# Four-layer graph network stack over 32 dense graphs in float32

A Trainium2 kernel in Tile, and a series of changes to it. Each change is traced through the code, then its result is given.

The kernel runs `program(b)` for 32 graphs of 512 nodes and width 128, and alternates two lanes stage by stage at each `yield`. TensorE does the transposes, the linear layers and the aggregations over `a` and `aT` into eight one-bank PSUM slots under the tag `ps`; ScalarE and VectorE empty the banks, and GpSimd takes the inverse square roots. Weights and biases stay in `const`, while `sb` gives every tag a fixed number of slots per lane, with `x_` and `a_` double-buffered so that `load(b + LANES)` runs ahead. The framework derives all semaphores from tile accesses, and a slot passes to its next tile only when every access of the earlier one is done. The Trainium skill (SBUF — State Buffer) puts the usable space at about 208 KiB per partition, and all slots of `const` and `sb` are reserved within it together.

## The inputs

The reference program's inputs, by name, type and shape:

~~~text
x: float32 [32, 512, 128]
adj: float32 [32, 512, 512]
L0_gnn_W: float32 [128, 128]
L0_gnn_b: float32 [128]
L1_gnn_W_in: float32 [128, 128]
L1_gnn_b_in: float32 [128]
L1_gnn_W_out: float32 [128, 128]
L1_gnn_b_out: float32 [128]
L1_gnn_W_node: float32 [128, 128]
L1_gnn_b_node: float32 [128]
L1_gnn_W_upd: float32 [128, 384]
L1_gnn_b_upd: float32 [128]
L2_gnn_ws0: float32 [128, 128]
L2_gnn_bs0: float32 [128]
L2_gnn_wd0: float32 [128, 128]
L2_gnn_bd0: float32 [128]
L2_gnn_wn0: float32 [128, 128]
L2_gnn_bn0: float32 [128]
L2_gnn_wu0: float32 [384, 128]
L2_gnn_bu0: float32 [128]
L2_gnn_ws1: float32 [128, 128]
L2_gnn_bs1: float32 [128]
L2_gnn_wd1: float32 [128, 128]
L2_gnn_bd1: float32 [128]
L2_gnn_wn1: float32 [128, 128]
L2_gnn_bn1: float32 [128]
L2_gnn_wu1: float32 [384, 128]
L2_gnn_bu1: float32 [128]
L2_gnn_ws2: float32 [256, 128]
L2_gnn_bs2: float32 [128]
L2_gnn_wd2: float32 [256, 128]
L2_gnn_bd2: float32 [128]
L2_gnn_wn2: float32 [256, 128]
L2_gnn_bn2: float32 [128]
L2_gnn_wu2: float32 [384, 128]
L2_gnn_bu2: float32 [128]
L2_gnn_ws3: float32 [384, 128]
L2_gnn_bs3: float32 [128]
L2_gnn_wd3: float32 [384, 128]
L2_gnn_bd3: float32 [128]
L2_gnn_wn3: float32 [384, 128]
L2_gnn_bn3: float32 [128]
L2_gnn_wu3: float32 [384, 128]
L2_gnn_bu3: float32 [128]
L3_gnn_W_msg: float32 [128, 128]
L3_gnn_b_msg: float32 [128]
L3_gnn_W_ih: float32 [384, 128]
L3_gnn_b_ih: float32 [384]
L3_gnn_W_hh: float32 [384, 128]
L3_gnn_b_hh: float32 [384]
~~~

## The kernel

This version passes the check below.

~~~python
from contextlib import ExitStack
import numpy as np
import concourse.bacc as bacc
import concourse.bass as bass
import concourse.tile as tile
from concourse import mybir
from concourse._compat import with_exitstack
from concourse.bass_utils import run_bass_kernel_spmd
from concourse.masks import make_identity
F32 = mybir.dt.float32
AF = mybir.ActivationFunctionType
ALU = mybir.AluOpType
AX = mybir.AxisListType
P = 128
B, N, D = 32, 512, 128
NC = N // P
LN_EPS = 1e-5
NORM_EPS = 1e-12
L2_CHUNKS = (1, 1, 2, 3)
LANES = 2
W_L0 = 0
W_L1_IO = W_L0 + D
W_L1_NODE = W_L1_IO + 2 * D
W_L1_UPD = W_L1_NODE + D
W_L2 = []
_at = W_L1_UPD + 3 * D
for _k in L2_CHUNKS:
    _sd, _n, _u = _at, _at + _k * 2 * D, _at + _k * 3 * D
    W_L2.append((_sd, _n, _u))
    _at = _u + 3 * D
W_L3_MSG = _at
W_L3_IH = W_L3_MSG + D
W_L3_HH = W_L3_IH + 3 * D
W_COLS = W_L3_HH + 3 * D
C_L0, C_L1_NODE, C_L1_UPD, C_L2, C_L3_IH, C_L3_HH = 0, 1, 2, 3, 11, 14
C_COLS = 17
R_L1_IO, R_L2, R_L3_MSG = 0, 2 * D, 10 * D
R_COLS = 11 * D
@with_exitstack
def gnn_stack(
    ctx: ExitStack,
    tc: tile.TileContext,
    x: bass.AP,
    adj: bass.AP,
    w: bass.AP,
    bcol: bass.AP,
    brow: bass.AP,
    out: bass.AP,
):
    nc = tc.nc
    const = ctx.enter_context(tc.tile_pool(name="const", bufs=1))
    sb = ctx.enter_context(tc.tile_pool(name="sb", bufs=1))
    psum = ctx.enter_context(tc.tile_pool(name="psum", bufs=8, space=bass.MemoryType.PSUM))
    loaded = {}
    def load(b):
        lane = b % LANES
        xt = sb.tile([P, NC, D], F32, name=f"x{b}", tag=f"x_{lane}", bufs=2)
        nc.sync.dma_start(xt, x[b].rearrange("(c p) d -> p c d", p=P))
        a = sb.tile([P, NC, N], F32, name=f"a{b}", tag=f"a_{lane}", bufs=2)
        nc.sync.dma_start(a, adj[b].rearrange("(c p) n -> p c n", p=P))
        loaded[b] = xt, a
    load(0)
    w_sb = const.tile([P, W_COLS], F32, name="w_sb")
    c_sb = const.tile([P, C_COLS], F32, name="c_sb")
    r_sb = const.tile([P, R_COLS], F32, name="r_sb")
    nc.scalar.dma_start(c_sb, bcol)
    nc.scalar.dma_start(w_sb[:, :W_L2[0][0]], w[:, :W_L2[0][0]])
    nc.scalar.dma_start(r_sb, bass.AP(tensor=brow.tensor, offset=brow.offset, ap=[[0, P], [1, R_COLS]]))
    load(1)
    nc.scalar.dma_start(w_sb[:, W_L2[0][0]:W_L2[2][0]], w[:, W_L2[0][0]:W_L2[2][0]])
    nc.scalar.dma_start(w_sb[:, W_L2[2][0]:], w[:, W_L2[2][0]:])
    ident = const.tile([P, P], F32, name="ident")
    make_identity(nc, ident)
    neg_half = const.tile([P, 3 * NC], F32, name="neg_half")
    nc.gpsimd.memset(neg_half, -0.5)
    half_rz = const.tile([P, 2], F32, name="half_rz")
    nc.vector.tensor_add(half_rz, c_sb[:, C_L3_IH:C_L3_IH + 2], c_sb[:, C_L3_HH:C_L3_HH + 2])
    nc.vector.tensor_scalar_mul(half_rz, half_rz, 0.5)
    def wt(col, n=D):
        return w_sb[:, col:col + n]
    def bc(col):
        return c_sb[:, col:col + 1]
    def program(b):
        lane = b % LANES
        def t(name, shape=(P, N), bufs=1):
            return sb.tile(list(shape), F32, name=f"{name}_{b}", tag=f"{name}_{lane}", bufs=bufs)
        def bank(name):
            return psum.tile([P, N], F32, name=f"ps_{name}_{b}", tag="ps")
        def inv_sqrt(dst, src, n):
            nc.gpsimd.tensor_tensor(dst, src, neg_half[:, :n], op=ALU.pow)
        xt, a = loaded.pop(b)
        if b + LANES < B:
            load(b + LANES)
        def normed(xin):
            st = t("bn", (P, NC, nc.vector.BN_STATS_DIM), 2)
            mv = t("mv", (P, NC, nc.vector.BN_AGGR_DIM), 2)
            for c in range(NC):
                nc.vector.bn_stats(st[:, c, :], xin[:, c, :])
            for c in range(NC):
                nc.vector.bn_aggr(mv[:, c, :], st[:, c, :])
            rs = t("rs", (P, 2, NC), 2)
            nc.vector.tensor_scalar_add(rs[:, 0, :], mv[:, :, 1], LN_EPS)
            inv_sqrt(rs[:, 1, :], rs[:, 0, :], NC)
            xh = t("xh", (P, NC, D), 2)
            for c in range(NC):
                nc.vector.tensor_scalar(xh[:, c, :], xin[:, c, :], mv[:, c, 0:1], rs[:, 1, c:c + 1],
                                        op0=ALU.subtract, op1=ALU.mult)
            return xh
        def transposed(src):
            ps = bank("t")
            for c in range(NC):
                nc.tensor.transpose(ps[:, c * P:(c + 1) * P], src[:, c * P:(c + 1) * P], ident)
            return ps
        def hidden_t(xin, tag):
            xh = normed(xin)
            yield
            ps = transposed(xh.rearrange("p c d -> p (c d)"))
            hT = t(tag)
            nc.scalar.activation(hT, ps, AF.Relu)
            return hT
        def residual(xin, yT, last=False):
            ps = transposed(yT)
            xo = t("x_out" if last else "x_res", (P, NC, D), 1 if last else 2)
            nc.vector.tensor_add(xo.rearrange("p c d -> p (c d)"), xin.rearrange("p c d -> p (c d)"), ps)
            return xo
        def linear_t(ps, weights, rhs):
            for k, (wk, rk) in enumerate(zip(weights, rhs, strict=True)):
                nc.tensor.matmul(ps, wk, rk, start=(k == 0), stop=(k == len(rhs) - 1))
        def aggregate(ps, feats, m, stop=True):
            for c in range(NC):
                nc.tensor.matmul(ps, feats[:, c, :], m[:, c, :], start=(c == 0), stop=(stop and c == NC - 1))
        def paired_rows(tag, nodes, wcols, rcol):
            sd = t(tag, (P, NC, 2 * D))
            for h in range(NC // 2):
                ps = bank("sd")
                for j in range(2):
                    c = 2 * h + j
                    for k, nk in enumerate(nodes):
                        nc.tensor.matmul(ps[:, j * 2 * D:(j + 1) * 2 * D], nk[:, c * P:(c + 1) * P],
                                         wt(wcols + k * 2 * D, 2 * D), start=(k == 0),
                                         stop=(k == len(nodes) - 1))
                nc.vector.tensor_add(sd[:, 2 * h:2 * h + 2, :], ps.rearrange("p (j v) -> p j v", j=2),
                                     r_sb[:, None, rcol:rcol + 2 * D].to_broadcast([P, 2, 2 * D]))
            return sd
        def elu_tail(dst, z, m, e):
            nc.scalar.activation(e, m, AF.Exp)
            nc.vector.scalar_tensor_tensor(dst, e, -1.0, z, op0=ALU.add, op1=ALU.max)
        stat = t("stat", (P, 3 * NC), 2)
        nc.vector.tensor_reduce(stat[:, 0:NC], a, AX.X, ALU.add)
        xh = normed(xt)
        yield
        aT = t("aT", (P, NC, N))
        for j in range(NC):
            ps = bank("aT")
            for i in range(NC):
                nc.tensor.transpose(ps[:, i * P:(i + 1) * P], a[:, i, j * P:(j + 1) * P], ident)
            (nc.vector.tensor_copy if j % 2 else nc.scalar.copy)(aT[:, j, :], ps)
        sq = t("z")
        for c in range(NC):
            nc.scalar.activation(sq, a[:, c, :], AF.Square, accum_out=stat[:, NC + c:NC + c + 1])
        for c in range(NC):
            nc.scalar.activation(sq, aT[:, c, :], AF.Square, accum_out=stat[:, 2 * NC + c:2 * NC + c + 1])
        clear = t("clear", (P, 3 * NC), 2)
        nc.vector.tensor_scalar_add(clear[:, :NC], stat[:, :NC], 1.0)
        nc.vector.tensor_scalar_max(clear[:, NC:], stat[:, NC:], NORM_EPS * NORM_EPS)
        inv = t("inv", (P, 3 * NC), 2)
        inv_sqrt(inv, clear, 3 * NC)
        yield
        rows = t("rows", (P, 3, N))
        for s in range(3):
            ps = bank("rows")
            for c in range(NC):
                k = s * NC + c
                nc.tensor.transpose(ps[:, c * P:(c + 1) * P], inv[:, k:k + 1].to_broadcast([P, P]), ident)
            nc.scalar.copy(rows[:, s, :], ps)
        yield
        hr = t("hr", (P, NC, D))
        for c in range(NC):
            nc.vector.tensor_scalar(hr[:, c, :], xh[:, c, :], 0.0, inv[:, c:c + 1], op0=ALU.max, op1=ALU.mult)
        ps = bank("agg")
        aggregate(ps, hr, aT, stop=False)
        for c in range(NC):
            nc.tensor.matmul(ps[:, c * P:(c + 1) * P], hr[:, c, :], ident, start=False, stop=(c == NC - 1))
        agg = t("agg_a", bufs=2)
        nc.vector.tensor_mul(agg, ps, rows[:, 0, :])
        yield
        ps = bank("lin")
        linear_t(ps, [wt(W_L0)], [agg])
        z = t("z")
        nc.scalar.activation(z, ps, AF.Identity, bias=bc(C_L0))
        yT = t("yT", bufs=2)
        nc.vector.scalar_tensor_tensor(yT, z, 0.01, z, op0=ALU.mult, op1=ALU.max)
        yield
        xr = residual(xt, yT)
        yield
        hT = yield from hidden_t(xr, "hT")
        yield
        io = paired_rows("sd", [hT], W_L1_IO, R_L1_IO)
        ps = bank("node")
        linear_t(ps, [wt(W_L1_NODE)], [hT])
        zn, mn, en, node = t("zn"), t("mn"), t("en"), t("self")
        nc.scalar.activation(zn, ps, AF.Identity, bias=bc(C_L1_NODE))
        nc.vector.tensor_scalar_min(mn, zn, 0.0)
        elu_tail(node, zn, mn, en)
        rep = t("rep", (P, NC, 2 * D))
        nc.vector.tensor_scalar_min(rep, io, 0.0)
        elu_tail(rep, io, rep, rep)
        yield
        ps = bank("agg")
        aggregate(ps, rep[:, :, :D], aT)
        agg_in = t("agg_a", bufs=2)
        nc.scalar.copy(agg_in, ps)
        ps = bank("agg")
        aggregate(ps, rep[:, :, D:], a)
        agg_out = t("agg_b", bufs=2)
        nc.vector.tensor_copy(agg_out, ps)
        yield
        ps = bank("upd")
        linear_t(ps, [wt(W_L1_UPD + k * D) for k in range(3)], [agg_in, node, agg_out])
        yT = t("yT", bufs=2)
        nc.scalar.activation(yT, ps, AF.Tanh, bias=bc(C_L1_UPD))
        yield
        xr = residual(xr, yT)
        yield
        nodes = yield from hidden_t(xr, "f0")
        yield
        stashed = [nodes]
        f = [nodes]
        for i, (wsd, wn, wu) in enumerate(W_L2):
            sd = paired_rows("sd", f, wsd, R_L2 + i * 2 * D)
            ps = bank("self")
            linear_t(ps, [wt(wn + k * D) for k in range(len(f))], f)
            self_rep = t("self")
            nc.scalar.activation(self_rep, ps, AF.Identity, bias=bc(C_L2 + 2 * i))
            yield
            ps = bank("agg")
            aggregate(ps, sd[:, :, :D], aT)
            src = t("agg_a", bufs=2)
            nc.vector.tensor_mul(src, ps, rows[:, 1, :])
            ps = bank("agg")
            aggregate(ps, sd[:, :, D:], a)
            dst = t("agg_b", bufs=2)
            nc.vector.tensor_mul(dst, ps, rows[:, 2, :])
            yield
            ps = bank("upd")
            linear_t(ps, [wt(wu + k * D) for k in range(3)], [src, self_rep, dst])
            y = t("yT", bufs=2) if i == 3 else t(f"f{i + 1}")
            nc.scalar.activation(y, ps, AF.Tanh, bias=bc(C_L2 + 2 * i + 1))
            yield
            stashed.append(y)
            f = {0: [y], 1: [y, stashed[1]], 2: [y, stashed[1], stashed[0]], 3: [y]}[i]
        xr = residual(xr, f[0])
        yield
        hT = yield from hidden_t(xr, "hT")
        yield
        ps = bank("msg")
        for c in range(NC):
            nc.tensor.matmul(ps[:, c * P:(c + 1) * P], hT[:, c * P:(c + 1) * P], wt(W_L3_MSG),
                             start=True, stop=True)
        msg = t("hr", (P, NC, D))
        nc.vector.tensor_add(msg, ps.rearrange("p (c v) -> p c v", c=NC),
                             r_sb[:, None, R_L3_MSG:R_L3_MSG + D].to_broadcast([P, NC, D]))
        ps_hn = bank("hn")
        linear_t(ps_hn, [wt(W_L3_HH + 2 * D)], [hT])
        hn = t("zn")
        nc.scalar.activation(hn, ps_hn, AF.Identity, bias=bc(C_L3_HH + 2))
        yield
        ps = bank("agg")
        aggregate(ps, msg, aT)
        mT = t("agg_a", bufs=2)
        nc.scalar.activation(mT, ps, AF.Tanh)
        yield
        gates = []
        for g in range(2):
            ps = bank("gate")
            linear_t(ps, [wt(W_L3_HH + g * D), wt(W_L3_IH + g * D)], [hT, mT])
            tg = t(("mn", "en")[g])
            nc.scalar.activation(tg, ps, AF.Tanh, bias=half_rz[:, g:g + 1], scale=0.5)
            gates.append(tg)
        ps = bank("in")
        linear_t(ps, [wt(W_L3_IH + 2 * D)], [mT])
        u = t("z")
        nc.vector.scalar_tensor_tensor(u, gates[0], 1.0, hn, op0=ALU.add, op1=ALU.mult)
        nc.vector.scalar_tensor_tensor(u, u, 0.5, ps, op0=ALU.mult, op1=ALU.add)
        n = t("self")
        nc.scalar.activation(n, u, AF.Tanh, bias=bc(C_L3_IH + 2))
        dl = t("agg_b", bufs=2)
        nc.vector.tensor_sub(dl, hT, n)
        nc.vector.scalar_tensor_tensor(dl, gates[1], 1.0, dl, op0=ALU.add, op1=ALU.mult)
        yT = t("yT", bufs=2)
        nc.vector.scalar_tensor_tensor(yT, dl, 0.5, n, op0=ALU.mult, op1=ALU.add)
        yield
        xo = residual(xr, yT, last=True)
        nc.sync.dma_start(out[b].rearrange("(c p) d -> p c d", p=P), xo)
    for first in range(0, B, LANES):
        running = [program(b) for b in range(first, first + LANES)]
        while running:
            for r in list(running):
                try:
                    next(r)
                except StopIteration:
                    running.remove(r)
def kernel(**inputs):
    g = {k: np.asarray(v) for k, v in inputs.items()}
    def rows(m):
        return [m[k:k + P] for k in range(0, m.shape[0], P)]
    w = [g["L0_gnn_W"], g["L1_gnn_W_in"].T, g["L1_gnn_W_out"].T, g["L1_gnn_W_node"].T]
    w += rows(g["L1_gnn_W_upd"].T)
    for i in range(4):
        for s, d in zip(rows(g[f"L2_gnn_ws{i}"]), rows(g[f"L2_gnn_wd{i}"])):
            w += [s, d]
        w += rows(g[f"L2_gnn_wn{i}"]) + rows(g[f"L2_gnn_wu{i}"])
    w += [g["L3_gnn_W_msg"].T, g["L3_gnn_W_ih"].T, g["L3_gnn_W_hh"].T]
    cols = [g["L0_gnn_b"], g["L1_gnn_b_node"], g["L1_gnn_b_upd"]]
    line = [g["L1_gnn_b_in"], g["L1_gnn_b_out"]]
    for i in range(4):
        cols += [g[f"L2_gnn_bn{i}"], g[f"L2_gnn_bu{i}"]]
        line += [g[f"L2_gnn_bs{i}"], g[f"L2_gnn_bd{i}"]]
    cols += list(g["L3_gnn_b_ih"].reshape(3, D)) + list(g["L3_gnn_b_hh"].reshape(3, D))
    line += [g["L3_gnn_b_msg"]]
    arrays = {
        "x": np.ascontiguousarray(g["x"]),
        "adj": np.ascontiguousarray(g["adj"]),
        "w": np.ascontiguousarray(np.concatenate(w, axis=1)),
        "bcol": np.ascontiguousarray(np.stack(cols, axis=1)),
        "brow": np.ascontiguousarray(np.concatenate(line)),
    }
    nc = bacc.Bacc("TRN2", target_bir_lowering=False, num_devices=1)
    args = [nc.dram_tensor(f"in_{k}", v.shape, F32, kind="ExternalInput").ap() for k, v in arrays.items()]
    args.append(nc.dram_tensor("out", (B, N, D), F32, kind="ExternalOutput").ap())
    with tile.TileContext(nc) as tc:
        gnn_stack(tc, *args)
    r = run_bass_kernel_spmd(nc, [{f"in_{k}": v for k, v in arrays.items()}], core_ids=[0])
    return r.results[0]["out"]
~~~

## The check

Each version is built for the chip and then run in the instruction-level simulator with its race detector on. The run must end, and the outputs must be finite and agree with the reference within bounds. A version can fail by a data race (a PSUM bank conflict among them), a semaphore race, a deadlock, NaN or inf, wrong values, a read of memory that it has not written, or a refusal by the build. The simulator fills memory that was never written with NaN and refuses most reads of bytes that still belong to an earlier tile. Tile gives a tile its slot at its first write; tiles of one tag take their slots in the order in which the code first writes them, while other ready work may be reordered; a deadlock over slots is found when the kernel is built.

## Change 1, to the kernel above

~~~diff
--- before.py
+++ after.py
@@ -120,7 +120,7 @@
             return hT
         def residual(xin, yT, last=False):
             ps = transposed(yT)
-            xo = t("x_out" if last else "x_res", (P, NC, D), 1 if last else 2)
+            xo = t("x_out" if last else "x_res", (P, NC, D), 2)
             nc.vector.tensor_add(xo.rearrange("p c d -> p (c d)"), xin.rearrange("p c d -> p (c d)"), ps)
             return xo
         def linear_t(ps, weights, rhs):
@@ -202,9 +202,10 @@
         nc.scalar.activation(zn, ps, AF.Identity, bias=bc(C_L1_NODE))
         nc.vector.tensor_scalar_min(mn, zn, 0.0)
         elu_tail(node, zn, mn, en)
+        m = t("m_io", (P, NC, 2 * D))
+        nc.vector.tensor_scalar_min(m, io, 0.0)
         rep = t("rep", (P, NC, 2 * D))
-        nc.vector.tensor_scalar_min(rep, io, 0.0)
-        elu_tail(rep, io, rep, rep)
+        elu_tail(rep, io, m, m)
         yield
         ps = bank("agg")
         aggregate(ps, rep[:, :, :D], aT)
~~~

The change gives `x_out` two buffers per lane and puts the clipped copy of `io` in a new tile `m` under tag `m_io`, so `rep` is written only by the last step of `elu_tail`. Two things are to be checked: whether all the slots of `const` and `sb` fit together in an SBUF partition, and whether `elu_tail(rep, io, m, m)` reads `io` unclipped and `m` before and after `Exp` as intended.

`const` holds `w_sb` with 6016 columns (23.5 KiB), `r_sb` with 1408 (5.5 KiB) and `ident` (0.5 KiB), so 29.5 KiB before its small tiles. Of 208 KiB usable, at most 178.5 KiB remains for `sb`.

In KiB, one lane reserves 16 for `a_`, 8 for `aT`, 6 for `rows`, 24 for the doubled `x_`, `xh`, `x_res`, `agg_a`, `agg_b` and `yT`, 8 for `sd` and `rep`, and 22 for the eleven single tags `hT`, `f0` to `f3`, `z`, `hr`, `zn`, `mn`, `en` and `self`. `x_out` now takes 4, and `m_io`, with 1024 floats, takes 4 more. That is 92 a lane and 184 for both, before any statistics tile. The pool `sb` cannot be placed, so the build ends there.

In `elu_tail`, `Exp` reads the clipped `m` and overwrites it in place. Then `scalar_tensor_tensor` takes the larger of `m - 1` and the untouched `io` into `rep`. The arithmetic is right, but it never runs.

Verdict: the build refuses it.

Result: the version was refused by the build.

~~~text
ValueError: Not enough space for pool "sb" with 185.375 kb per partition, max_allocated=0 in MemoryType.SB. There was 178.15625 kb per partition left
  Pool allocated at kernel.py:52
  line 333, in kernel: gnn_stack(tc, *args)
~~~

## Change 2, to the kernel above

~~~diff
--- before.py
+++ after.py
@@ -120,7 +120,7 @@
             return hT
         def residual(xin, yT, last=False):
             ps = transposed(yT)
-            xo = t("x_out" if last else "x_res", (P, NC, D), 1 if last else 2)
+            xo = t("x_out" if last else "x_res", (P, NC, D), 2)
             nc.vector.tensor_add(xo.rearrange("p c d -> p (c d)"), xin.rearrange("p c d -> p (c d)"), ps)
             return xo
         def linear_t(ps, weights, rhs):
~~~

The change gives the tag `x_out` two buffers per lane where it had one. Two things are to be checked: whether the slots of `const` and `sb`, with one more `x_out` tile for each lane, fit in an SBUF partition, and whether each `x_out` slot is rewritten only after the store to `out` that reads its earlier tile has finished.

`const` takes 23.5 KiB for `w_sb`, 5.5 for `r_sb`, 0.5 for `ident` and 0.2 for its small tiles, which leaves 178.3 of 208 KiB. A lane of `sb` reserves, in KiB, 16 for `a_`, 8 for `aT`, 6 for `rows`, 24 for six doubled 2 KiB tags, 8 for `sd` and `rep`, 22 for eleven single 2 KiB tags, and now 4 for `x_out`. That is 88, and the statistics tags `bn`, `mv`, `rs`, `stat`, `clear` and `inv` add less than 0.75. Two lanes need under 177.5 KiB, so both pools fit.

Each lane writes 16 `x_out` tiles over two slots, so the tile of graph `b + 4` takes the slot of graph `b`. Its writer is the `tensor_add` in `residual`; its only reader is the `nc.sync.dma_start` to `out[b]`. The slot's release depends on that store, and the Trainium skill (DMA: Bandwidth & Descriptors) says the full count of 16 means that all data has landed. The store waits for no later tile, so the rewrite is both ordered and reachable.

Verdict: it passes the check.

Result: the version passed the check.

## Change 3, to the kernel above

~~~diff
--- before.py
+++ after.py
@@ -1,4 +1,5 @@
 from contextlib import ExitStack
+from itertools import chain
 import numpy as np
 import concourse.bacc as bacc
 import concourse.bass as bass
@@ -18,6 +19,7 @@
 NORM_EPS = 1e-12
 L2_CHUNKS = (1, 1, 2, 3)
 LANES = 2
+LAG = 18
 W_L0 = 0
 W_L1_IO = W_L0 + D
 W_L1_NODE = W_L1_IO + 2 * D
@@ -292,14 +294,11 @@
         yield
         xo = residual(xr, yT, last=True)
         nc.sync.dma_start(out[b].rearrange("(c p) d -> p c d", p=P), xo)
-    for first in range(0, B, LANES):
-        running = [program(b) for b in range(first, first + LANES)]
-        while running:
-            for r in list(running):
-                try:
-                    next(r)
-                except StopIteration:
-                    running.remove(r)
+    lanes = [chain.from_iterable(program(b) for b in range(lane, B, LANES)) for lane in range(LANES)]
+    for _ in range(LAG):
+        next(lanes[0])
+    while lanes:
+        lanes = [r for r in lanes if next(r, lanes) is not lanes]
 def kernel(**inputs):
     g = {k: np.asarray(v) for k, v in inputs.items()}
     def rows(m):
~~~

The change replaces the pairwise run of `program` with one chained generator per lane and advances lane 0 by `LAG` stages before the two lanes alternate. Two things are to be checked: whether every `x_`, `a_` and `ps` slot can be released before the tile that waits for it in the new order, and whether the loop with sentinel `lanes` runs every `program(b)` to its end, after its `load(b)`.

The `x_` and `a_` tags are per lane with two slots. The first stage of `program(b)` issues `load(b + LANES)`, which takes the slots of graph `b - 2`. Their last readers are `residual(xt, yT)` and the final `aggregate(ps, sd[:, :, D:], a)`, both in `program(b - 2)`, which the chain has exhausted before it starts `program(b)`. Of the slots that pass from tile to tile, the lanes share only the eight `ps` slots; every `sb` tag is per lane and keeps its order. Each `bank(...)` is filled by TensorE and read by ScalarE or VectorE before the next `yield`, into tiles whose slots were last accessed earlier in the same lane. Every slot wait therefore points back in code order, and no circle can form.

`range(lane, B, LANES)` is evaluated when each inner generator is made, so lane 0 gets even graphs and lane 1 odd ones. A program has 32 yields, so `LAG` of 18 stops inside `program(0)`. A yield returns `None`, which keeps the lane; an exhausted chain returns the old list `lanes`, which drops it after the last store has been issued. `load(0)` and `load(1)` come first, and each later load precedes its `loaded.pop(b)` in that lane.

Verdict: it passes the check.

Result: the version passed the check.

## Change 4, on top of change 2

~~~diff
--- before.py
+++ after.py
@@ -155,7 +155,7 @@
             for i in range(NC):
                 nc.tensor.transpose(ps[:, i * P:(i + 1) * P], a[:, i, j * P:(j + 1) * P], ident)
             (nc.vector.tensor_copy if j % 2 else nc.scalar.copy)(aT[:, j, :], ps)
-        sq = t("z")
+        sq = t("sq")
         for c in range(NC):
             nc.scalar.activation(sq, a[:, c, :], AF.Square, accum_out=stat[:, NC + c:NC + c + 1])
         for c in range(NC):
~~~

The change moves the scratch tile `sq`, which receives the squared values, from the tag `z` to a tag of its own. Two things are to be checked: whether the slots of `const` and `sb`, with `sq` added in both lanes beside the doubled `x_out`, fit in an SBUF partition, and whether nothing reads the elements of `sq`, only the sums in `stat`.

`const` needs 23.5 KiB for `w_sb`, 5.5 for `r_sb` and 0.5 for `ident`, so of 208 KiB at most 178.5 remains for `sb`. In the version it starts from, a lane reserves, in KiB, 16 for `a_`, 8 for `aT`, 6 for `rows`, 8 for `sd` and `rep`, 28 for the seven doubled 2 KiB tags including `x_out`, and 22 for the eleven single ones. That is 88.

The tag `z` keeps its slot, because `z = t("z")` and `u = t("z")` still use it. The line `sq = t("sq")` therefore adds a whole slot of 512 floats, 2 KiB, in each lane. The total becomes 90 a lane and 180 for two, before `bn`, `mv`, `rs`, `stat`, `clear` and `inv` are counted. That already exceeds 178.5, so `sb` cannot be placed and the build refuses it.

The elements of `sq` are written by eight `Square` activations and read by no instruction; `clear` takes only the sums in `stat`. That place holds, but the allocation is met before anything can run.

Verdict: the build refuses it.

Result: the version was refused by the build.

~~~text
ValueError: Not enough space for pool "sb" with 181.375 kb per partition, max_allocated=0 in MemoryType.SB. There was 178.15625 kb per partition left
  Pool allocated at kernel.py:52
  line 332, in kernel: gnn_stack(tc, *args)
~~~

## Change 5, on top of change 3

~~~diff
--- before.py
+++ after.py
@@ -157,7 +157,7 @@
             for i in range(NC):
                 nc.tensor.transpose(ps[:, i * P:(i + 1) * P], a[:, i, j * P:(j + 1) * P], ident)
             (nc.vector.tensor_copy if j % 2 else nc.scalar.copy)(aT[:, j, :], ps)
-        sq = t("z")
+        sq = t("sq")
         for c in range(NC):
             nc.scalar.activation(sq, a[:, c, :], AF.Square, accum_out=stat[:, NC + c:NC + c + 1])
         for c in range(NC):
~~~

The change gives the scratch tile `sq` its own tag in each lane, so that it no longer shares the slot of `z`, in the version whose lanes run `LAG` stages apart. Two things are to be checked: whether the slots of `const` and `sb`, with `sq` added in both lanes, fit in an SBUF partition, and whether reuse of the single `sq` slot by successive programs of a lane is ordered.

`const` takes 29.7 KiB: 23.5 for `w_sb`, 5.5 for `r_sb`, 0.5 for `ident` and 0.2 for small tiles. That leaves 178.3 of 208 KiB. In KiB, a lane of `sb` reserves 16 for `a_`, 8 for `aT`, 6 for `rows`, 24 for six doubled 2 KiB tags, 8 for `sd` and `rep`, 22 for eleven single 2 KiB tags, 2 for the single `x_out`, and 2 for the new `sq`. That makes 88, and the statistics tags add less than 0.75. Two lanes stay under 177.5, so everything fits. The lag between lanes changes no slot count.

The tags `sq_0` and `sq_1` are separate, so only programs of one lane share a slot. Each program writes `sq` with eight `Square` activations on ScalarE, and no instruction reads it. The chain exhausts `program(b)` before `program(b + 2)` reaches its first `Square`. That write takes the slot only when the earlier tile's eight accesses are done, and none of those eight waits for anything in the later program. The reuse is ordered and cannot lock.

Verdict: it passes the check.

Result: the version passed the check.

## Change 6, to the kernel above

~~~diff
--- before.py
+++ after.py
@@ -155,7 +155,7 @@
             for i in range(NC):
                 nc.tensor.transpose(ps[:, i * P:(i + 1) * P], a[:, i, j * P:(j + 1) * P], ident)
             (nc.vector.tensor_copy if j % 2 else nc.scalar.copy)(aT[:, j, :], ps)
-        sq = t("z")
+        sq = t("sq")
         for c in range(NC):
             nc.scalar.activation(sq, a[:, c, :], AF.Square, accum_out=stat[:, NC + c:NC + c + 1])
         for c in range(NC):
~~~

The change gives the scratch tile `sq`, the output of the `Square` activations, its own tag instead of the tag `z`. Two things are to be checked: whether the `accum_out` sums in `stat` remain complete before `clear` reads them, and whether the slots of `const` and `sb`, with one more tile for each lane, fit in an SBUF partition.

`stat` has 12 columns. `tensor_reduce` writes columns 0 to 3, the four `Square` activations on `a` write 4 to 7 through `accum_out`, and the four on `aT` write 8 to 11. The two writes of `clear` read `stat[:, :NC]` and `stat[:, NC:]`, so the second depends on all eight activations, and the framework makes VectorE wait for ScalarE there. The tile `sq` only receives the squares, and nothing reads it. Its tag does not alter any of these dependencies, and the sums are complete when `clear` reads them.

`const` uses 29.7 KiB, mostly the 6016 columns of `w_sb` and the 1408 of `r_sb`, which leaves 178.3 of 208. A lane of `sb` holds, in KiB, 16 for `a_`, 8 for `aT`, 6 for `rows`, 24 for six doubled 2 KiB tags, 8 for `sd` and `rep`, 24 for twelve single 2 KiB tags with `x_out`, and 2 for `sq`. That is 88, plus under 0.75 of statistics. Two lanes need less than 177.5, so the pools fit.

Verdict: it passes the check.

Result: the version passed the check.

## Change 7, on top of change 3

~~~diff
--- before.py
+++ after.py
@@ -204,9 +204,10 @@
         nc.scalar.activation(zn, ps, AF.Identity, bias=bc(C_L1_NODE))
         nc.vector.tensor_scalar_min(mn, zn, 0.0)
         elu_tail(node, zn, mn, en)
+        m = t("m_io", (P, NC, 2 * D))
+        nc.vector.tensor_scalar_min(m, io, 0.0)
         rep = t("rep", (P, NC, 2 * D))
-        nc.vector.tensor_scalar_min(rep, io, 0.0)
-        elu_tail(rep, io, rep, rep)
+        elu_tail(rep, io, m, m)
         yield
         ps = bank("agg")
         aggregate(ps, rep[:, :, :D], aT)
~~~

The change writes the clipped copy of `io` to a new tile `m` under tag `m_io` and leaves `rep` to be written only by the last step of `elu_tail`. Two things are to be checked: whether `elu_tail(rep, io, m, m)` stays right with `Exp` run in place on `m`, and whether the slots of `const` and `sb`, with `m_io` in both lanes, fit in an SBUF partition.

`tensor_scalar_min(m, io, 0.0)` writes the clipped copy. In `elu_tail(rep, io, m, m)` the activation reads `m` and writes `Exp` of it over the same elements, one for one. The `scalar_tensor_tensor` that follows reads that `m` and the unchanged `io`, and writes the larger of `m - 1` and `io` to `rep`. The tracked dependencies through `m` order the three steps, so the values are right.

`const` takes 23.5 KiB for `w_sb`, 5.5 for `r_sb` and 0.5 for `ident`, so at most 178.5 of 208 KiB remains. In KiB, a lane of `sb` reserves 16 for `a_`, 8 for `aT`, 6 for `rows`, 24 for the doubled `x_`, `xh`, `x_res`, `agg_a`, `agg_b` and `yT`, 8 for `sd` and `rep`, 22 for eleven single 2 KiB tags, and 2 for `x_out`: 86. The tag `m_io`, shaped `(P, NC, 2 * D)`, adds 1024 floats, 4 KiB. At 90 a lane the two lanes ask for 180 before any statistics tile, so `sb` does not fit and the build refuses it.

Verdict: the build refuses it.

Result: the version was refused by the build.

~~~text
ValueError: Not enough space for pool "sb" with 181.375 kb per partition, max_allocated=0 in MemoryType.SB. There was 178.15625 kb per partition left
  Pool allocated at kernel.py:54
  line 332, in kernel: gnn_stack(tc, *args)
~~~
